# A change to a kernel

A Trainium2 kernel in Tile for eight cores. Each change is traced through the code before it is run; then its result is given, and at the end why.

## The reference

~~~python
import numpy as np
import jax
import jax.numpy as jnp
def _softmax(x, axis=-1):
    return jax.nn.softmax(x, axis=axis)
def _gelu(x):
    return jax.nn.gelu(x, approximate=True)
def _silu(x):
    return jax.nn.silu(x)
def _sigmoid(x):
    return jax.nn.sigmoid(x)
def _layernorm(x, axis=-1, eps=1e-05):
    m = jnp.mean(x, axis=axis, keepdims=True)
    v = jnp.var(x, axis=axis, keepdims=True)
    return (x - m) / jnp.sqrt(v + eps)
def _scatter_add(tgt, idx, src, axis=0):
    return tgt.at[idx].add(src)
def _segment_sum(src, seg, n):
    return jax.ops.segment_sum(src, seg, n)
kernel_name = 'mk_seq_preln_d1_jaxref_r4_d5dede'
def setup_float32(seed: int=0):
    np.random.seed(seed)
    _w = jnp.asarray
    def _L0_attn_setup():
        import math
        import jax, jax.numpy as jnp
        import numpy as np
        D_MODEL = 256
        N_HEADS = 16
        HEAD_DIM = D_MODEL // N_HEADS
        B, L = (1, 1024)
        def _slopes(n_heads):
            ratio = 2.0 ** (-8.0 / n_heads)
            return jnp.asarray([ratio ** (i + 1) for i in range(n_heads)], dtype=jnp.float32)
        key = jax.random.key(0)
        ks = jax.random.split(key, 5)
        scale = 1.0 / math.sqrt(D_MODEL)
        return {'x': jax.random.normal(ks[0], (B, L, D_MODEL), dtype=jnp.float32), 'q_w': jax.random.normal(ks[1], (D_MODEL, D_MODEL), dtype=jnp.float32) * scale, 'k_w': jax.random.normal(ks[2], (D_MODEL, D_MODEL), dtype=jnp.float32) * scale, 'v_w': jax.random.normal(ks[3], (D_MODEL, D_MODEL), dtype=jnp.float32) * scale, 'o_w': jax.random.normal(ks[4], (D_MODEL, D_MODEL), dtype=jnp.float32) * scale}
    _L0_attn_in = _L0_attn_setup()
    def _L0_ffn_setup():
        import jax, jax.numpy as jnp
        import numpy as np
        B, S, D, F, E = (8, 256, 256, 1024, 8)
        EPS = 1e-05
        key = jax.random.key(0)
        ks = jax.random.split(key, 4)
        s = 0.02
        return {'input_features': jax.random.normal(ks[0], (B, S, D), jnp.float32), 'centroids': jax.random.normal(ks[1], (E, D), jnp.float32) * 0.1, 'ln_g': jnp.ones((E, D), jnp.float32), 'ln_b': jnp.zeros((E, D), jnp.float32), 'w1': jax.random.normal(ks[2], (E, D, F), jnp.float32) * s, 'b1': jnp.zeros((E, F), jnp.float32), 'w2': jax.random.normal(ks[3], (E, F, D), jnp.float32) * s, 'b2': jnp.zeros((E, D), jnp.float32)}
    _L0_ffn_in = _L0_ffn_setup()
    _d = {'L0_attn_x': _L0_attn_in['x'], 'L0_attn_q_w': _L0_attn_in['q_w'], 'L0_attn_k_w': _L0_attn_in['k_w'], 'L0_attn_v_w': _L0_attn_in['v_w'], 'L0_attn_o_w': _L0_attn_in['o_w'], 'L0_ffn_centroids': _L0_ffn_in['centroids'], 'L0_ffn_ln_g': _L0_ffn_in['ln_g'], 'L0_ffn_ln_b': _L0_ffn_in['ln_b'], 'L0_ffn_w1': _L0_ffn_in['w1'], 'L0_ffn_b1': _L0_ffn_in['b1'], 'L0_ffn_w2': _L0_ffn_in['w2'], 'L0_ffn_b2': _L0_ffn_in['b2']}
    _x0 = _d['L0_attn_x']
    _d['L0_attn_x'] = jax.random.normal(jax.random.fold_in(jax.random.key(0), 1), (4, 1024, 256), dtype=_x0.dtype)
    del _x0
    return _d
def reference_float32(L0_attn_x, L0_attn_q_w, L0_attn_k_w, L0_attn_v_w, L0_attn_o_w, L0_ffn_centroids, L0_ffn_ln_g, L0_ffn_ln_b, L0_ffn_w1, L0_ffn_b1, L0_ffn_w2, L0_ffn_b2):
    def _L0_attn_ref(x, q_w, k_w, v_w, o_w):
        import math
        import jax, jax.numpy as jnp
        import numpy as np
        D_MODEL = 256
        N_HEADS = 16
        HEAD_DIM = D_MODEL // N_HEADS
        B, L = (1, 1024)
        def _slopes(n_heads):
            ratio = 2.0 ** (-8.0 / n_heads)
            return jnp.asarray([ratio ** (i + 1) for i in range(n_heads)], dtype=jnp.float32)
        b, l, _ = x.shape
        def proj(w):
            return (x @ w).reshape(b, l, N_HEADS, HEAD_DIM).transpose(0, 2, 1, 3)
        q, k, v = (proj(q_w), proj(k_w), proj(v_w))
        scale = math.sqrt(HEAD_DIM)
        scores = jnp.einsum('bhid,bhjd->bhij', q, k) / scale
        pos = jnp.arange(l)
        distance = jnp.abs(pos[None, :] - pos[:, None]).astype(jnp.float32)
        alibi = -distance[None, :, :] * _slopes(N_HEADS)[:, None, None]
        scores = scores + alibi[None]
        causal = pos[None, :] <= pos[:, None]
        scores = jnp.where(causal[None, None], scores, -jnp.inf)
        attn = jax.nn.softmax(scores, axis=-1)
        out = jnp.einsum('bhij,bhjd->bhid', attn, v)
        out = out.transpose(0, 2, 1, 3).reshape(b, l, D_MODEL)
        return out @ o_w
    def _L0_ffn_ref(input_features, centroids, ln_g, ln_b, w1, b1, w2, b2):
        import jax, jax.numpy as jnp
        import numpy as np
        B, S, D, F, E = (8, 256, 256, 1024, 8)
        EPS = 1e-05
        x = input_features.reshape(-1, D)
        aff = jax.lax.stop_gradient(x @ centroids.T)
        eid = jnp.argmax(aff, axis=-1)
        alpha = jax.nn.sigmoid(jnp.sum(x * centroids[eid], axis=-1, keepdims=True))
        mu = jnp.mean(x, axis=-1, keepdims=True)
        var = jnp.mean((x - mu) ** 2, axis=-1, keepdims=True)
        xn = (x - mu) * jax.lax.rsqrt(var + EPS)
        xln = xn * ln_g[eid] + ln_b[eid]
        onehot = jax.nn.one_hot(eid, E, dtype=x.dtype)
        ffn = jnp.zeros_like(x)
        for e in range(E):
            h = jax.nn.relu(xln @ w1[e] + b1[e])
            ffn = ffn + onehot[:, e:e + 1] * (h @ w2[e] + b2[e])
        out = x + alpha * ffn
        return out.reshape(input_features.shape)
    x = L0_attn_x
    x = x + _L0_attn_ref(_layernorm(x, axis=-1), L0_attn_q_w, L0_attn_k_w, L0_attn_v_w, L0_attn_o_w)
    x = x + _L0_ffn_ref(_layernorm(x, axis=-1), L0_ffn_centroids, L0_ffn_ln_g, L0_ffn_ln_b, L0_ffn_w1, L0_ffn_b1, L0_ffn_w2, L0_ffn_b2)
    return x
_drawn_inputs = setup_float32
def setup_float32(seed=0):
    import zlib
    import numpy as np
    out = dict(_drawn_inputs(seed))
    spreads = {'L0_ffn_ln_g': (1.0, 0.6),
     'L0_ffn_ln_b': (0.0, 0.8),
     'L0_ffn_b1': (0.0, 0.41),
     'L0_ffn_b2': (0.0, 0.1)}
    factors = {}
    for name, (base, spread) in spreads.items():
        noise = np.random.default_rng([zlib.crc32(name.encode()), seed]).standard_normal(out[name].shape)
        drawn = base * np.exp(spread * noise) if base else spread * noise
        out[name] = jnp.asarray(drawn.astype(out[name].dtype))
    for name, factor in factors.items():
        out[name] = (out[name] * factor).astype(out[name].dtype)
    return out
def setup_inputs():
    return {k: jnp.asarray(v).astype(jnp.bfloat16) for k, v in setup_float32(0).items()}
def reference(**inputs):
    out = reference_float32(**{k: v.astype(jnp.float32) for k, v in inputs.items()})
    return jax.tree.map(lambda v: v.astype(jnp.bfloat16), out)
~~~

## The kernel

This version passes the check below.

~~~python
import numpy as np
import ml_dtypes
import concourse.bass as bass
import concourse.tile as tile
from concourse import mybir
BF = mybir.dt.bfloat16
F32 = mybir.dt.float32
I16 = mybir.dt.int16
U32 = mybir.dt.uint32
A = mybir.ActivationFunctionType
OP = mybir.AluOpType
AX = mybir.AxisListType
EPS = 1e-5
SEGS = ((0, 2), (2, 4))
NH = 16
CAP = 64
def input_shard_spec():
    return {"L0_attn_x": (("core_a", "core_b"), None, None)}
def _bf(a):
    return np.asarray(a, dtype=np.float32).astype(ml_dtypes.bfloat16)
def _const_tables():
    ident = np.eye(128, dtype=np.float32)
    upper = np.triu(np.ones((128, 128), np.float32), 1)
    ones = np.ones((128, 128), np.float32)
    base = np.tile(np.arange(8, dtype=np.float32) * (CAP / 128.0), (128, 2))
    kaux = np.zeros((128, 1024), np.float32)
    k = np.arange(1024)
    for i in range(4):
        kaux[32 * i + 16] = (k // 128) * 128
        kaux[32 * i + 17] = (k // 128) * 128
        kaux[32 * i + 18] = k % 128
        kaux[32 * i + 19] = k % 128
        kaux[32 * i + 20] = 1.0
    ratio = 2.0 ** (-8.0 / NH)
    qtab = np.zeros((2, 1024), np.float32)
    qtab[0, 0:512] = 1.0
    qtab[1, 0:512] = 2 * np.arange(512) + 64
    for h in range(NH):
        s = np.float32(4.0 * ratio ** (h + 1))
        hi = np.float32(_bf(s))
        lo = np.float32(_bf(s - hi))
        r = 512 + 32 * h
        qtab[0, r + 16 : r + 20] = [hi, lo, hi, lo]
        qtab[1, r + 20] = -s
    main = np.concatenate([ident, upper, ones, base], axis=1)
    kl = np.arange(128)[:, None]
    jj = np.arange(64)[None, :]
    mask = np.stack([(kl <= 2 * jj + c).astype(np.float32) for c in range(2)])
    iota = np.tile(np.arange(8 * CAP, dtype=np.int16), (128, 1))
    return _bf(main), _bf(kaux), _bf(qtab), _bf(mask), iota
def kernel(tc, ins, outs):
    nc = tc.nc
    V, S, T, G = nc.vector, nc.scalar, nc.tensor, nc.gpsimd
    x = ins["L0_attn_x"]
    out = outs[0]
    main_np, kaux_np, qtab_np, mask_np, iota_np = _const_tables()
    main_d = nc.inline_tensor(main_np, name="c_main")
    kaux_d = nc.inline_tensor(kaux_np, name="c_kaux")
    qtab_d = nc.inline_tensor(qtab_np, name="c_qtab")
    mask_d = nc.inline_tensor(mask_np, name="c_mask")
    iota_d = nc.inline_tensor(iota_np, name="c_iota")
    S.preload_act_table_set("natural_log_exp_and_others")
    par_t = T.snap(T.partition_id() % 2)
    par_s = nc.sync.snap(nc.sync.partition_id() % 2)
    with (
        tc.tile_pool(name="cst", bufs=1) as cp,
        tc.tile_pool(name="wk", bufs=2) as wp,
        tc.tile_pool(name="ps", bufs=2, space=bass.MemoryType.PSUM) as pp,
    ):
        def pm():
            return pp.tile([128, 512], F32, name="m", tag="m", bufs=2)
        def pb():
            return pp.tile([128, 2, 512], F32, name="s", tag="s", bufs=3)
        xt = cp.tile([128, 8, 256], BF, name="xt")
        xr = x[0].rearrange("(n p) d -> p n d", p=128)
        wqn = cp.tile([128, 2, 256], BF, name="wqn")
        wkn = cp.tile([128, 2, 256], BF, name="wkn")
        wv = cp.tile([128, 2, 256], BF, name="wv")
        cm = cp.tile([128, main_np.shape[1]], BF, name="cm")
        kaux = cp.tile([128, 1024], BF, name="kaux")
        qtab = cp.tile([128, 1024], BF, name="qtab")
        G.memset(qtab[:], 0.0)
        nc.sync.dma_start(xt[:, 0:2], xr[:, 0:2])
        nc.scalar.dma_start(wkn[:], ins["L0_attn_k_w"].rearrange("(a p) n -> p a n", p=128))
        nc.sync.dma_start(xt[:, 2:4], xr[:, 2:4])
        nc.scalar.dma_start(cm[:], main_d[:, :])
        nc.sync.dma_start(kaux[:], kaux_d[:, :])
        nc.scalar.dma_start(wqn[:], ins["L0_attn_q_w"].rearrange("(a p) n -> p a n", p=128))
        nc.sync.dma_start(xt[:, 4:8], xr[:, 4:8])
        nc.sync.dma_start(qtab[0:2], qtab_d[:, :])
        nc.sync.dma_start(wv[:], ins["L0_attn_v_w"].rearrange("(a p) n -> p a n", p=128))
        mask = cp.tile([128, 64], BF, name="mask")
        nc.sync.dma_start(mask[:], mask_d[bass.ds(par_s, 1)].rearrange("c p j -> p (c j)"))
        xo = cp.tile([128, 4, 256], BF, name="xo")
        nc.sync.dma_start(xo[:], x[0].rearrange("(n p c) d -> p n c d", p=128, c=2)[:, :, bass.ds(par_s, 1), :].rearrange("p n c d -> p n (c d)"))
        ow = cp.tile([128, 2, 256], BF, name="ow")
        nc.sync.dma_start(ow[:], ins["L0_attn_o_w"].rearrange("(a p) n -> p a n", p=128))
        cent = cp.tile([8, 256], BF, name="cent")
        nc.sync.dma_start(cent[:], ins["L0_ffn_centroids"][:, :])
        gb = cp.tile([8, 2, 256], BF, name="gb")
        nc.sync.dma_start(gb[:, 0], ins["L0_ffn_ln_g"][:, :])
        nc.sync.dma_start(gb[:, 1], ins["L0_ffn_ln_b"][:, :])
        b1n = cp.tile([64, 128], BF, name="b1n")
        nc.sync.dma_start(b1n[:], ins["L0_ffn_b1"].rearrange("e (a p) -> (e a) p", p=128))
        iota = cp.tile([128, 8 * CAP], I16, name="iota")
        nc.sync.dma_start(iota[:], iota_d[:, :])
        b2r = cp.tile([128, 4, 256], BF, name="b2r")
        for hf in range(2):
            src = ins["L0_ffn_b2"].rearrange("(s h) d -> h s d", h=2)[hf : hf + 1]
            nc.sync.dma_start(b2r[64 * hf : 64 * hf + 64], src.broadcast_to([64, 4, 256]))
        w1 = cp.tile([128, 8, 2, 1024], BF, name="w1")
        w2 = cp.tile([128, 8, 8, 256], BF, name="w2")
        for e in range(0, 8, 2):
            nc.sync.dma_start(w1[:, e : e + 2], ins["L0_ffn_w1"][e : e + 2].rearrange("e (a p) f -> p e a f", p=128))
            nc.sync.dma_start(w2[:, e : e + 2], ins["L0_ffn_w2"][e : e + 2].rearrange("e (a p) d -> p e a d", p=128))
        ident = cm[:, 0:128]
        upper = cm[:, 128:256]
        ones = cm[:, 256:384]
        base2 = cm[:, 384:400]
        eps = cp.tile([128, 1], F32, name="eps")
        G.memset(eps[:], EPS)
        eps2 = cp.tile([128, 1], F32, name="eps2")
        G.memset(eps2[:], EPS * EPS)
        zer = cp.tile([128, 272], BF, name="zer")
        V.memset(zer[:], 0.0)
        wq = cp.tile([128, 2, 16, 32], BF, name="wq")
        wk = cp.tile([128, 2, 16, 32], BF, name="wk")
        va = cp.tile([128, 8, 16, 17], BF, name="va")
        NPD = 8
        pds = [cp.tile([128, 2, 512], BF, name=f"pd{i}") for i in range(NPD)]
        xn = cp.tile([128, 8, 256], BF, name="xn")
        xnT = [cp.tile([128, 2, 256], BF, name=f"xnT{q}") for q in range(4)]
        KT = cp.tile([128, 4, 1024], BF, name="KT")
        QT = cp.tile([128, 4, 512], BF, name="QT")
        lns = {}
        def ln(q):
            mv = wp.tile([128, 2, 2], F32, name="mv", bufs=4)
            rs = wp.tile([128, 2], F32, name="rs", bufs=4)
            st = wp.tile([128, 2, 6], F32, name="st")
            for n in range(2):
                V.bn_stats(st[:, n], xt[:, 2 * q + n])
            for n in range(2):
                V.bn_aggr(mv[:, n], st[:, n])
            lns[q] = (mv, rs)
        def lnr(q):
            mv, rs = lns[q]
            S.activation(rs[:], mv[:, :, 1], A.Ln, bias=eps[:])
            S.activation(rs[:], rs[:], A.Exp, scale=-0.5)
        def ln2(q):
            mv, rs = lns[q]
            if q == 0:
                for n in range(2):
                    V.tensor_scalar(xn[:, 2 * q + n], xt[:, 2 * q + n], mv[:, n, 0:1], rs[:, n : n + 1], OP.subtract, OP.mult)
                return
            nm = wp.tile([128, 2], F32, name="nm", bufs=4)
            G.tensor_tensor(nm[:], mv[:, :, 0], rs[:], OP.mult)
            G.tensor_scalar(nm[:], nm[:], -1.0, 0.0, OP.mult, OP.add)
            for n in range(2):
                G.tensor_scalar(xn[:, 2 * q + n], xt[:, 2 * q + n], rs[:, n : n + 1], nm[:, n : n + 1], OP.mult, OP.add)
        def tr_q(q):
            pt = pm()[:].bitcast(BF)[:, 0:512].rearrange("p (a n t) -> p a n t", a=2, n=2)
            for n in range(2):
                for d in range(2):
                    T.transpose(pt[:, d, n], xn[:, 2 * q + n, 128 * d : 128 * d + 128], ident)
            dst = xnT[q][:].rearrange("p a (n t) -> p a n t", n=2)
            if q == 0:
                V.tensor_copy(dst, pt[:])
            else:
                S.copy(dst, pt[:])
        def k_q(q):
            ts = slice(256 * q, 256 * q + 256)
            pk = pb()
            for g2 in range(2):
                for gg in range(2):
                    g = 2 * g2 + gg
                    for d in range(2):
                        T.matmul(pk[:, g2, 256 * gg : 256 * gg + 256], lhsT=wk[:, d, 4 * g : 4 * g + 4].rearrange("p h r -> p (h r)"), rhs=xnT[q][:, d], start=d == 0, stop=d == 1)
            V.tensor_tensor(KT[:, :, ts], pk[:].rearrange("p b (g t) -> p (b g) t", g=2), kaux[:, ts].unsqueeze(1).broadcast_to([128, 4, 256]), OP.add)
        def q_q(q):
            ts = slice(256 * q, 256 * q + 256)
            js = slice(128 * q, 128 * q + 128)
            pq = pb()[:, 0].rearrange("p (g t) -> p g t", g=4)
            for g in range(4):
                for d in range(2):
                    rhs = xnT[q][:, d].rearrange("p (j c) -> p c j", c=2)[:, bass.ds(par_t, 1), :].rearrange("p c j -> p (c j)")
                    T.matmul(pq[:, g], lhsT=wq[:, d, 4 * g : 4 * g + 4].rearrange("p h r -> p (h r)"), rhs=rhs, start=d == 0, stop=False)
                T.matmul(pq[:, g], lhsT=qtab[:, 512 + 128 * g : 640 + 128 * g], rhs=qtab[:, js], start=False, stop=True)
            S.copy(QT[:, :, js], pq[:])
        def v_q(q):
            pv = pm()
            pv = pv[:].rearrange("p (n t) -> p n t", n=2)
            for nn in range(2):
                n = 2 * q + nn
                for d in range(2):
                    T.matmul(pv[:, nn], lhsT=xnT[q][:, d, 128 * nn : 128 * nn + 128], rhs=wv[:, d], start=d == 0, stop=d == 1)
            S.copy(va[:, 2 * q : 2 * q + 2, :, 0:16], pv[:].rearrange("p n (h r) -> p n h r", h=16))
        xoT = cp.tile([128, 2, 512], BF, name="xoT")
        cT = cp.tile([128, 2, 2, 8], BF, name="cT")
        gbT = cp.tile([128, 2, 2, 8], BF, name="gbT")
        b1T = cp.tile([128, 8, 8], F32, name="b1T")
        rO = cp.tile([128, 2, 264], BF, name="rO")
        rX = cp.tile([128, 2, 264], BF, name="rX")
        ocl = cp.tile([128, 2, 8], BF, name="ocl")
        def pre_gen():
            cmean = cp.tile([8, 1], F32, name="cmean")
            V.reduce_sum(cmean[:], cent[:], axis=AX.X)
            V.tensor_scalar_mul(cmean[:], cmean[:], 1.0 / 256.0)
            cc = cp.tile([8, 256], F32, name="cc")
            V.tensor_scalar(cc[:], cent[:], cmean[:], None, OP.subtract)
            chl = cp.tile([8, 2, 256], BF, name="chl")
            V.tensor_copy(chl[:, 0], cc[:])
            V.tensor_tensor(chl[:, 1], cc[:], chl[:, 0], OP.subtract)
            yield 0
            pt = pm()[:].bitcast(BF)
            for i in range(2):
                for d in range(2):
                    T.transpose(pt[:, 16 * i + 8 * d : 16 * i + 8 * d + 8], chl[:, i, 128 * d : 128 * d + 128], ident[0:8, 0:8])
                    T.transpose(pt[:, 32 + 16 * i + 8 * d : 32 + 16 * i + 8 * d + 8], gb[:, i, 128 * d : 128 * d + 128], ident[0:8, 0:8])
            T.transpose(pt[:, 64:128], b1n[:], ident[0:64, 0:64])
            V.tensor_copy(cT[:].rearrange("p i d e -> p (i d e)"), pt[:, 0:32])
            V.tensor_copy(gbT[:].rearrange("p i d e -> p (i d e)"), pt[:, 32:64])
            V.tensor_copy(b1T[:].rearrange("p e a -> p (e a)"), pt[:, 64:128])
            yield 400
            pt = pm()[:].bitcast(BF).rearrange("p (a n t) -> p a n t", a=2, n=4)
            for a in range(2):
                for d in range(2):
                    T.transpose(pt[:, a, d], ow[:, a, 128 * d : 128 * d + 128], ident)
            owT = cp.tile([128, 2, 2, 128], BF, name="owT")
            V.tensor_copy(owT[:], pt[:, :, 0:2])
            yield 300
            poc = pm()
            for a in range(2):
                for q, (d, i) in enumerate(((0, 0), (0, 1), (1, 0), (1, 1))):
                    T.matmul(poc[:, 8 * a : 8 * a + 8], lhsT=owT[:, a, d], rhs=cT[:, i, d], start=q == 0, stop=q == 3)
            V.tensor_copy(rO[:, :, 256:264], poc[:, 0:16].rearrange("p (a e) -> p a e", a=2))
            V.tensor_tensor(ocl[:], poc[:, 0:16].rearrange("p (a e) -> p a e", a=2), rO[:, :, 256:264], OP.subtract)
            V.tensor_copy(rO[:, :, 0:256], ow[:])
            V.tensor_copy(rX[:, :, 256:264], cT[:, 0])
            yield 300
            pt = pm()[:].bitcast(BF).rearrange("p (a n t) -> p a n t", a=2, n=4)
            for n in range(4):
                for d in range(2):
                    T.transpose(pt[:, d, n], xo[:, n, 128 * d : 128 * d + 128], ident)
            V.tensor_copy(xoT[:].rearrange("p a (n t) -> p a n t", n=4), pt[:])
            yield 600
        accs = {}
        ons = {}
        x1s = {}
        def waves(qc):
            blocks = list(range(2 * qc))
            out_ = []
            for g in range(4):
                out_.append((qc, g, True, blocks[:2]))
                rest = blocks[2:]
                for i in range(0, len(rest), 4):
                    out_.append((qc, g, False, rest[i : i + 4]))
            return out_
        state = dict(u=0, kv=0, ln=None)
        def s_wave(w):
            qc, g, diag, blks = w
            j0 = 128 * qc
            pieces = []
            col = 0
            if diag:
                pieces = [(2 * qc + 1, j0 + 64, 64, 0), (2 * qc, j0, 128, 64)]
                col = 192
            for kb in blks:
                pieces.append((kb, j0, 128, col))
                col += 128
            ps = [pb(), pb()]
            for kb, jq, n, c0 in pieces:
                for i in range(4):
                    rows = slice(32 * i, 32 * i + 32)
                    T.matmul(ps[i // 2][:, i % 2, c0 : c0 + n], lhsT=KT[rows, g, 128 * kb : 128 * kb + 128], rhs=QT[rows, g, jq : jq + n], start=True, stop=True)
            return dict(w=w, ps=ps, pieces=pieces, col=col)
        def exp_wave(r):
            qc, g, diag, blks = r["w"]
            r["P"] = []
            for i in range(2):
                if diag:
                    pt_ = pds[state["u"] % NPD]
                    state["u"] += 1
                    off = 64
                else:
                    pt_ = wp.tile([128, 2, 512], BF, name="pf", bufs=6)
                    off = 0
                S.activation(pt_[:, :, off : off + r["col"]], r["ps"][i][:, :, 0 : r["col"]], A.Exp, scale=0.25)
                if diag:
                    mk = pt_[:, :, 64:192].rearrange("p h (r j) -> p h r j", r=2)
                    eng = V if (qc == 0 and i == 1) else G
                    eng.tensor_tensor(mk, mk, mask[:].unsqueeze(1).unsqueeze(1).broadcast_to([128, 2, 2, 64]), OP.mult)
                r["P"].append(pt_)
            r["off"] = off
        oTs = {}
        def pv_group(rs, extra):
            qc, g = rs[0]["w"][0], rs[0]["w"][1]
            acc = pm()
            T.matmul(acc[:, 0:68], lhsT=zer[:, 0:128], rhs=zer[:, 0:68], start=True, stop=False, skip_group_check=True)
            av = acc[:, 0:68].rearrange("p (h r) -> p h r", r=17)
            for r in rs:
                for i in range(4):
                    todo = [(kb, c0 + r["off"]) for kb, jq, n, c0 in r["pieces"]]
                    if r["w"][2]:
                        todo[0] = (todo[0][0], 0)
                    for kb, c0 in reversed(todo):
                        T.matmul(av[:, i], lhsT=r["P"][i // 2][:, i % 2, c0 : c0 + 128], rhs=va[:, kb, 4 * g + i], start=False, stop=False, skip_group_check=True)
            for i in range(extra):
                T.matmul(acc[:, 0:272], lhsT=zer[:, 0:128], rhs=zer[:], start=False, stop=False, skip_group_check=True)
            if g == 0:
                ons[qc] = wp.tile([128, 16, 16], BF, name="on")
                oTs[qc] = wp.tile([128, 2, 128], BF, name="oT")
            rec = wp.tile([128, 4], F32, name="rec")
            V.reciprocal(rec[:], av[:, :, 16])
            V.tensor_tensor(ons[qc][:, 4 * g : 4 * g + 4], av[:, :, 0:16], rec[:].unsqueeze(2).broadcast_to([128, 4, 16]), OP.mult)
        def otr(qc, a, on_act):
            pt = pm()[:].bitcast(BF)[:, 0:128]
            onf = ons[qc][:].rearrange("p h r -> p (h r)")
            T.transpose(pt, onf[:, 128 * a : 128 * a + 128], ident)
            if on_act:
                S.copy(oTs[qc][:, a], pt)
            else:
                V.tensor_copy(oTs[qc][:, a], pt)
        def project(qc):
            oT = oTs[qc]
            x1 = pm()
            js = slice(128 * qc, 128 * qc + 128)
            for a in range(2):
                T.matmul(x1[:, 0:264], lhsT=xoT[:, a, js], rhs=rX[:, a], start=a == 0, stop=False, skip_group_check=True)
                T.matmul(x1[:, 256:264], lhsT=xoT[:, a, js], rhs=cT[:, 1, a], start=False, stop=False, skip_group_check=True)
            for a in range(2):
                T.matmul(x1[:, 0:264], lhsT=oT[:, a], rhs=rO[:, a], start=False, stop=False, skip_group_check=True)
                T.matmul(x1[:, 256:264], lhsT=oT[:, a], rhs=ocl[:, a], start=False, stop=a == 1, skip_group_check=True)
            x1b = wp.tile([128, 264], F32, name="x1b", bufs=4)
            V.tensor_copy(x1b[:], x1[:, 0:264])
            x1s[qc] = x1b
        def g_otr(qc, a):
            otr(qc, a, False)
            yield 100
        def g_proj(qc):
            yield from g_otr(qc, 1)
            project(qc)
            yield 500
            route1(qc, qc // 2)
            yield 0
        mxs = {}
        def route1(qc, k):
            if k not in mxs:
                mx = wp.tile([128, 2, 8], F32, name="mx")
                ix = wp.tile([128, 2, 8], U32, name="ix")
                oh = wp.tile([128, 2, 8], BF, name="oh")
                mv = wp.tile([128, 2, 2], F32, name="mv2")
                mxs[k] = (mx, ix, oh, mv)
            mx, ix, oh, mv = mxs[k]
            c = qc % 2
            V.max_with_indices(mx[:, c], ix[:, c], x1s[qc][:, 256:264])
            V.tensor_scalar(oh[:, c], iota[:, 0:8], ix[:, c, 0:1], None, OP.is_equal)
            st = wp.tile([128, 6], F32, name="st2")
            V.bn_stats(st[:], x1s[qc][:, 0:256])
            V.bn_aggr(mv[:, c], st[:])
        obs = {}
        def moe_gen(k, tail):
            nq = 2
            mx, ix, oh, mv = mxs[k]
            xs = [x1s[2 * k], x1s[2 * k + 1]]
            def bank():
                return pb()[:, 0] if tail else pm()[:]
            pr = bank()
            T.matmul(pr[:, 0 : 8 * nq], lhsT=ones, rhs=base2[:, 0 : 8 * nq], start=True, stop=False, skip_group_check=True)
            for c in range(nq):
                T.matmul(pr[:, 8 * c : 8 * c + 8], lhsT=upper, rhs=oh[:, c], start=False, stop=False, skip_group_check=True)
                for c2 in range(c):
                    T.matmul(pr[:, 8 * c : 8 * c + 8], lhsT=ones, rhs=oh[:, c2], start=False, stop=False, skip_group_check=True)
            rr = wp.tile([128, 2, nq], F32, name="rr")
            S.activation(rr[:, 0], mv[:, :, 1], A.Ln, bias=eps[:])
            S.activation(rr[:, 1], mv[:, :, 1], A.Ln, bias=eps2[:], scale=1.0 + EPS)
            S.activation(rr[:], rr[:], A.Exp, scale=-0.5)
            sl = wp.tile([128, nq, 8], F32, name="sl")
            V.tensor_tensor(sl[:], pr[:, 0 : 8 * nq].rearrange("p (c e) -> p c e", c=nq), oh[:], OP.mult)
            slot = wp.tile([128, nq], F32, name="slot")
            V.reduce_sum(slot[:], sl[:], axis=AX.X)
            yield 200
            perm = wp.tile([128, nq, 8 * CAP], BF, name="perm")
            for c in range(nq):
                V.tensor_scalar(perm[:, c], iota[:], slot[:, c : c + 1], None, OP.is_equal)
            xn2 = wp.tile([128, nq, 256], BF, name="xn2")
            for c in range(nq):
                V.tensor_scalar(xn2[:, c], xs[c][:, 0:256], mv[:, c, 0:1], rr[:, 1, c : c + 1], OP.subtract, OP.mult)
            yield 0
            ns = 8 * CAP // 128
            xg = wp.tile([128, 2, 8, CAP], BF, name="xg")
            for d in range(2):
                pg = bank()
                for c in range(nq):
                    T.matmul(pg[:], lhsT=xn2[:, c, 128 * d : 128 * d + 128], rhs=perm[:, c], start=c == 0, stop=c == nq - 1)
                pgv = pg[:].rearrange("p (e t) -> p e t", e=8)
                xt_ = wp.tile([128, 8, CAP], BF, name="xgt")
                V.tensor_tensor(xt_[:], pgv, gbT[:, 0, d].unsqueeze(2).broadcast_to([128, 8, CAP]), OP.mult)
                (V if tail else G).tensor_tensor(xg[:, d], xt_[:], gbT[:, 1, d].unsqueeze(2).broadcast_to([128, 8, CAP]), OP.add)
                yield 560
            pT = wp.tile([128, ns, nq, 128], BF, name="pT")
            bs = wp.tile([128, nq, 256], F32, name="bs")
            al = wp.tile([128, nq], F32, name="al")
            ysb = wp.tile([128, ns, 256], BF, name="ysb")
            hsb = {}
            def misc():
                pt = bank().bitcast(BF).rearrange("p (s c t) -> p s c t", s=ns, c=1024 // 128 // ns)
                for s in range(ns):
                    for c in range(nq):
                        T.transpose(pt[:, s, c], perm[:, c, 128 * s : 128 * s + 128], ident)
                if tail:
                    S.copy(pT[:], pt[:, :, 0:nq])
                else:
                    V.tensor_copy(pT[:], pt[:, :, 0:nq])
            def misc2():
                mr = wp.tile([128, nq], F32, name="mr")
                V.tensor_tensor(mr[:], mv[:, :, 0], rr[:, 0], OP.mult)
                r1p = wp.tile([128, nq], F32, name="r1p")
                V.tensor_scalar_add(r1p[:], rr[:, 0], 1.0)
                for c in range(nq):
                    V.tensor_scalar(bs[:, c], xs[c][:, 0:256], r1p[:, c : c + 1], mr[:, c : c + 1], OP.mult, OP.subtract)
                V.tensor_tensor(al[:], mx[:, :, 0], rr[:, 0], OP.mult)
                S.activation(al[:], al[:], A.Exp, scale=-1.0)
                V.tensor_scalar(al[:], al[:], 1e30, 1.0, OP.min, OP.add)
                V.reciprocal(al[:], al[:])
            def s1(e):
                phv = bank().rearrange("p (a t) -> p a t", a=8)
                for a in range(8):
                    for d in range(2):
                        T.matmul(phv[:, a], lhsT=w1[:, e, d, 128 * a : 128 * a + 128], rhs=xg[:, d, e], start=d == 0, stop=d == 1)
                hb = wp.tile([128, 8, CAP], BF, name="hb")
                V.tensor_tensor(hb[:], phv[:], b1T[:, e].unsqueeze(2).broadcast_to([128, 8, CAP]), OP.add)
                hr = wp.tile([128, 8, CAP], BF, name="hr", bufs=5)
                if tail:
                    S.activation(hr[:], hb[:], A.Relu)
                else:
                    V.tensor_scalar_max(hr[:], hb[:], 0.0)
                hsb[e] = hr
            def s2(s):
                py = bank()
                for a in range(8):
                    for i in range(2):
                        T.matmul(py[64 * i : 64 * i + 64, 0:256], lhsT=hsb[2 * s + i][:, a], rhs=w2[:, 2 * s + i, a], start=a == 0, stop=a == 7)
                V.tensor_tensor(ysb[:, s], py[:, 0:256], b2r[:, s], OP.add)
            s1(0)
            yield 530
            s1(1)
            yield 530
            misc()
            yield 500
            for s in range(ns):
                if s + 1 < ns:
                    s1(2 * s + 2)
                    yield 530
                    s1(2 * s + 3)
                    yield 530
                if s == 0:
                    misc2()
                s2(s)
                yield 1100
            ob = wp.tile([128, nq, 256], BF, name="ob")
            for c in range(nq):
                pf = bank()
                for s in range(ns):
                    T.matmul(pf[:, 0:256], lhsT=pT[:, s, c], rhs=ysb[:, s], start=s == 0, stop=s == ns - 1)
                V.scalar_tensor_tensor(ob[:, c], pf[:, 0:256], al[:, c : c + 1], bs[:, c], OP.mult, OP.add)
                yield 550
            obs[k] = ob
        def send(qcs, ob):
            nq = len(qcs)
            ev = cp.tile([128, 8, nq * 256], BF, name=f"ev{qcs[0]}")
            with tc.collective(replica_groups=[list(range(8))], shared_outs=[ev[:]], sems=1) as ccx:
                (recv,) = ccx.sems
                ccx.remote_dma_broadcast_einops(ev[:], ob[:].rearrange("p c d -> p (c d)"), remote_sem=recv, repeat="R p f -> S p R f")
                ccx.wait_inc(recv, 16, acquire=[ev[:]])
            dst = out.rearrange("b (n p c) d -> b c p n d", p=128, c=2)
            for r in range(8):
                nc.sync.dma_start(dst[r // 2, r % 2, :, qcs[0] : qcs[0] + nq], ev[:, r].rearrange("p (n d) -> p n d", n=nq))
        queue = []
        hi = []
        def step():
            for q in (hi, queue):
                while q:
                    try:
                        return next(q[0])
                    except StopIteration:
                        q.pop(0)
            return None
        def drain():
            while step() is not None:
                pass
        ET = mybir.EngineType
        with tc.manual_schedule(engines={ET.PE, ET.Activation, ET.DVE, ET.Pool}):
            V.memset(wk[:], 0.0)
            V.memset(wq[:], 0.0)
            V.memset(va[:, :, :, 16], 1.0)
            wu = pb()
            def warm(n):
                for i in range(n):
                    T.matmul(wu[:, 0, 0:272], lhsT=zer[:, 0:128], rhs=zer[:], start=True, stop=True)
            warm(13)
            G.tensor_copy(wk[:, :, :, 0:16], wkn[:].rearrange("p a (h r) -> p a h r", r=16))
            G.tensor_copy(wq[:, :, :, 0:16], wqn[:].rearrange("p a (h r) -> p a h r", r=16))
            ln(0)
            lnr(0)
            ln(1)
            lnr(1)
            ln2(0)
            tr_q(0)
            warm(4)
            ln2(1)
            ln(2)
            ln(3)
            lnr(2)
            ln2(2)
            k_q(0)
            tr_q(1)
            lnr(3)
            ln2(3)
            for i in range(NPD):
                G.memset(pds[i][:, :, 0:64], 0.0)
            G.memset(rX[:], 0.0)
            for a in range(2):
                G.tensor_copy(rX[:, a, 128 * a : 128 * a + 128], ident)
            q_q(0)
            v_q(0)
            k_q(1)
            tr_q(2)
            pre = pre_gen()
            next(pre)
            q_q(1)
            v_q(1)
            k_q(2)
            tr_q(3)
            q_q(2)
            v_q(2)
            next(pre)
            k_q(3)
            next(pre)
            q_q(3)
            v_q(3)
            next(pre)
            next(pre)
            allw = [w for qc in range(4) for w in waves(qc)]
            nw = len(allw)
            def dur(w):
                return 2 * (60 + 1.67 * ((192 if w[2] else 0) + 128 * len(w[3])))
            def scost(w):
                return 216 + 0.51 * ((192 if w[2] else 0) + 128 * len(w[3]))
            def pcost(w):
                return 100 * ((2 if w[2] else 0) + len(w[3]))
            recs = {0: s_wave(allw[0])}
            credit = 0.0
            STRETCH = 1.1
            def fill():
                nonlocal credit
                while credit > 0:
                    c = step()
                    if c is None:
                        credit = 0.0
                    else:
                        credit -= max(c, 100)
                    return
            groups = {}
            for t, w in enumerate(allw):
                groups.setdefault((w[0], w[1]), []).append(t)
            todo_g = list(groups.items())
            def do_group(t):
                nonlocal credit
                if not todo_g or todo_g[0][1][-1] > t - 2:
                    return
                (qc, g), ts = todo_g.pop(0)
                pv_group([recs[i] for i in ts], (1, 4, 0, 0)[qc])
                credit -= sum(pcost(allw[i]) for i in ts)
                if g == 1:
                    hi.append(g_otr(qc, 0))
                if g == 3 and qc < 3:
                    hi.append(g_proj(qc))
                    if qc == 1:
                        queue.append(moe_gen(0, False))
            for t in range(nw):
                exp_wave(recs[t])
                w = allw[t]
                D = STRETCH * dur(w)
                credit = max(min(credit, 0), -800)
                do_group(t)
                credit += D / 2
                fill()
                if t + 1 < nw:
                    recs[t + 1] = s_wave(allw[t + 1])
                    credit -= scost(allw[t + 1])
                credit += D / 2
                fill()
            while todo_g:
                do_group(nw + 8)
            drain()
            send([0, 1], obs[0])
        with tc.manual_schedule(engines={ET.PE, ET.Activation, ET.DVE, ET.Pool}):
            queue.append(g_proj(3))
            drain()
            queue.append(moe_gen(1, True))
            drain()
        send([2, 3], obs[1])
~~~

## The check

Each version is built for the chip and then run in the instruction-level simulator with its race detector on. The run must end, and the outputs must be finite and agree with the reference within bounds. A version can fail by a data race, a semaphore race, a deadlock, NaN or inf, wrong values, a read of memory that it has not written, or a refusal by the build. The simulator fills memory that was never written with NaN and refuses most reads of bytes that still belong to an earlier tile. Tile gives a tile its slot at its first write; tiles of one tag take their slots in the order in which the code first writes them, while other ready work may be reordered; a deadlock over slots is found when the kernel is built.

## Change 1, to the kernel above

~~~diff
--- before.py
+++ after.py
@@ -127,7 +127,8 @@
         wk = cp.tile([128, 2, 16, 32], BF, name="wk")
         va = cp.tile([128, 8, 16, 17], BF, name="va")
         NPD = 8
-        pds = [cp.tile([128, 2, 512], BF, name=f"pd{i}") for i in range(NPD)]
+        pda = cp.tile([128, NPD, 2, 512], BF, name="pda")
+        pds = [pda[:, i] for i in range(NPD)]
         xn = cp.tile([128, 8, 256], BF, name="xn")
         xnT = [cp.tile([128, 2, 256], BF, name=f"xnT{q}") for q in range(4)]
         KT = cp.tile([128, 4, 1024], BF, name="KT")
@@ -256,7 +257,7 @@
                     out_.append((qc, g, False, rest[i : i + 4]))
             return out_
         state = dict(u=0, kv=0, ln=None)
-        def s_wave(w):
+        def s_wave(w, nwarm=0):
             qc, g, diag, blks = w
             j0 = 128 * qc
             pieces = []
@@ -268,6 +269,8 @@
                 pieces.append((kb, j0, 128, col))
                 col += 128
             ps = [pb(), pb()]
+            for i in range(nwarm):
+                T.matmul(ps[0][:, 0, 0:272], lhsT=zer[:, 0:128], rhs=zer[:], start=True, stop=True)
             for kb, jq, n, c0 in pieces:
                 for i in range(4):
                     rows = slice(32 * i, 32 * i + 32)
@@ -493,11 +496,12 @@
             V.memset(wk[:], 0.0)
             V.memset(wq[:], 0.0)
             V.memset(va[:, :, :, 16], 1.0)
+            V.memset(pda[:, :, :, 0:64], 0.0)
             wu = pb()
             def warm(n):
                 for i in range(n):
                     T.matmul(wu[:, 0, 0:272], lhsT=zer[:, 0:128], rhs=zer[:], start=True, stop=True)
-            warm(13)
+            warm(15)
             G.tensor_copy(wk[:, :, :, 0:16], wkn[:].rearrange("p a (h r) -> p a h r", r=16))
             G.tensor_copy(wq[:, :, :, 0:16], wqn[:].rearrange("p a (h r) -> p a h r", r=16))
             ln(0)
@@ -516,49 +520,58 @@
             tr_q(1)
             lnr(3)
             ln2(3)
-            for i in range(NPD):
-                G.memset(pds[i][:, :, 0:64], 0.0)
             G.memset(rX[:], 0.0)
             for a in range(2):
                 G.tensor_copy(rX[:, a, 128 * a : 128 * a + 128], ident)
             q_q(0)
             v_q(0)
+            allw = [w for qc in range(4) for w in waves(qc)]
+            nw = len(allw)
+            recs = {}
             k_q(1)
+            recs[0] = s_wave(allw[0])
             tr_q(2)
+            exp_wave(recs[0])
             pre = pre_gen()
             next(pre)
             q_q(1)
+            recs[1] = s_wave(allw[1])
             v_q(1)
+            exp_wave(recs[1])
             k_q(2)
             tr_q(3)
+            recs[2] = s_wave(allw[2])
+            exp_wave(recs[2])
             q_q(2)
             v_q(2)
             next(pre)
+            recs[3] = s_wave(allw[3])
+            exp_wave(recs[3])
             k_q(3)
             next(pre)
             q_q(3)
             v_q(3)
             next(pre)
+            recs[4] = s_wave(allw[4])
             next(pre)
-            allw = [w for qc in range(4) for w in waves(qc)]
-            nw = len(allw)
             def dur(w):
                 return 2 * (60 + 1.67 * ((192 if w[2] else 0) + 128 * len(w[3])))
             def scost(w):
                 return 216 + 0.51 * ((192 if w[2] else 0) + 128 * len(w[3]))
             def pcost(w):
                 return 100 * ((2 if w[2] else 0) + len(w[3]))
-            recs = {0: s_wave(allw[0])}
             credit = 0.0
             STRETCH = 1.1
+            cols = 0
             def fill():
-                nonlocal credit
+                nonlocal credit, cols
                 while credit > 0:
                     c = step()
                     if c is None:
                         credit = 0.0
                     else:
                         credit -= max(c, 100)
+                        cols += 1.9 * c if c > 300 else 0
                     return
             groups = {}
             for t, w in enumerate(allw):
@@ -569,7 +582,7 @@
                 if not todo_g or todo_g[0][1][-1] > t - 2:
                     return
                 (qc, g), ts = todo_g.pop(0)
-                pv_group([recs[i] for i in ts], (1, 4, 0, 0)[qc])
+                pv_group([recs[i] for i in ts], 0)
                 credit -= sum(pcost(allw[i]) for i in ts)
                 if g == 1:
                     hi.append(g_otr(qc, 0))
@@ -577,7 +590,7 @@
                     hi.append(g_proj(qc))
                     if qc == 1:
                         queue.append(moe_gen(0, False))
-            for t in range(nw):
+            for t in range(4, nw):
                 exp_wave(recs[t])
                 w = allw[t]
                 D = STRETCH * dur(w)
@@ -586,7 +599,9 @@
                 credit += D / 2
                 fill()
                 if t + 1 < nw:
-                    recs[t + 1] = s_wave(allw[t + 1])
+                    n = max(0, min(5, int((1500 - cols) / 272)))
+                    recs[t + 1] = s_wave(allw[t + 1], n)
+                    cols = max(-800, cols + 272 * n - 900)
                     credit -= scost(allw[t + 1])
                 credit += D / 2
                 fill()
~~~

### Trace

1. Hunks, in diff order.
 - `pda` replaces eight `pd{i}` tiles; `pds[i]` becomes the view `pda[:, i]`.
 - `s_wave` gains `nwarm` matmuls into `ps[0]`, bank 0, columns 0:272 (tag `s`, three slots of two banks).
 - `V.memset(pda[:, :, :, 0:64], 0.0)` is added; `warm(13)` becomes 15.
 - The Pool memsets of `pds` go.
 - `s_wave` 0..4 and `exp_wave` 0..3 move up among the projections.
 - `cols` is added to `fill`.
 - `extra` becomes 0.
 - The main loop starts at `t = 4`, with `n` warm matmuls per later wave.

2. `pda` space and indexing. Eight tiles of 2*512*2 = 2048 bytes were 16384 bytes per partition; `pda` is 8*2048 = 16384. `pt_[:, :, off : off + r["col"]]` on `pda[:, i]` is still a 3-D view [128, 2, cols], and `r["P"][i // 2][:, i % 2, ...]` still selects one head.

3. Zero columns. Does every `P` tile get 0:64 zeroed before `pv_group` reads from column 0? `pda[:, :, :, 0:64]` covers all eight tiles and both heads, and is traced on DVE before every wave. `exp_wave` writes from column 64 up, so the zeros persist. The removed Pool memsets wrote the same bytes.

4. Inputs of the early waves. `waves(0)` yields four diagonal waves with no blocks, using KT columns 0:256 and QT columns 0:128. Both are written by `k_q(0)` and `q_q(0)`, traced before `recs[0]`. Wave 4 is (qc 1, g 0), with key blocks 3, 2, 0, 1 (KT 0:512) and QT 128:256; `k_q(1)` and `q_q(1)` come before it. `va` is read only by `pv_group`, later.

5. Slots of tag `s`, in first-write order: wu 1, k0 2, q0 3, k1 1, wave 0 in 2 and 3, q1 1, wave 1 in 2 and 3, k2 1, wave 2 in 2 and 3, q2 1, wave 3 in 2 and 3, k3 1, q3 2, wave 4 in 3 and 1. Could one wait on a reader traced later? Wave 1 needs `exp_wave(recs[0])`, traced earlier; k3 needs the q2 copy; q3 needs exp 3; wave 4 needs exp 3 and the k3 add. Each reader is traced before the next owner's first matmul, so no cycle appears. Wave 5 takes 2 and 3: the q3 copy and exp 4 both precede it.

6. Warm matmuls inside `s_wave`. They write `ps[0][:, 0, 0:272]` with `start=True, stop=True` and are followed by score matmuls with `start=True` in that bank. By the Trainium skill's PSUM page, a starting matmul clears the bank's written bits and overwrites its outputs, so nothing accumulates. `exp_wave` reads `0 : r["col"]`, all of it written by the pieces (192, or 448 with two blocks). The four row tiles i = 0..3 go to four different banks. The warm matmul precedes the piece matmuls on TensorE and spans all rows.

7. `cols` and `extra`. `cols` is bound in `kernel` before `fill` declares it nonlocal; `range(0)` is legal. At `t = 4` with cols 0, n = min(5, int(1500/272)) = 5, an integer.

8. Reuse of `pds`. `pt_ = pds[state["u"] % NPD]` advances twice per diagonal wave, so eight tiles hold four waves. The early calls run u from 0 to 7: wave 0 in `pds[0]`, `pds[1]`; wave 1 in 2, 3; wave 2 in 4, 5; wave 3 in 6, 7. No `do_group` call, and hence no `pv_group`, is traced among them. Who reads wave 0 before u wraps?

9. First trip of the loop, `t = 4`. The line order is `exp_wave(recs[t])`, then `do_group(t)`. Wave 4 is diagonal, so u = 8 and 9 give `pds[0]` and `pds[1]`: columns 64:512 are overwritten and 64:192 masked. Then `do_group(4)` tests 0 > 2, which is false, and pops group (0, 0). `pv_group([recs[0]], 0)` reads `r["P"]`, which is `pds[0]` and `pds[1]`, at columns 0:128 and 128:256. Those now hold wave 4's exponentials for queries 128..255 against key blocks 3 and 2, yet they multiply `va[:, 1]` and `va[:, 0]`. In the old loop wave 0's group was popped at t = 2, two trips before exp 4.

10. Could dependency tracking save the old data? `pds` views are fixed bytes of one tile, not slots that rotate. Tracking orders the PE read after the ScalarE and Pool writes traced before it, so the read deterministically sees wave 4. It is therefore neither a race nor a stale-tile read.

11. Following trips. At t = 5, exp 5 takes `pds[2..3]` before group 1 reads wave 1 there; t = 6 and t = 7 do the same for groups 2 and 3. All 16 heads of qc = 0 are wrong. At t = 8, wave 8 is (qc 2, g 0, diagonal), u = 16 and 17, `pds[0..1]`, and group 4 (wave 4) is popped after it: wrong again. Wave 9 is not diagonal, so at t = 9 group 5 reads `pds[2..3]` before wave 10 refills them, and the lag is recovered there.

12. Size of the error. The overwritten weights keep the ALiBi shape and causal mask, so the sums in column 16 stay positive and `V.reciprocal` stays finite. The content scores q·k/4 belong to other tokens, so the softmax weights differ by order-one factors over all of qc = 0, a quarter of this core's queries. The error enters the residual and then the argmax over experts, which can route rows elsewhere. The check's exact bounds are not printed; an error this broad far exceeds bf16 rounding.

13. Weighing. The slot order, the warm matmuls, the memset and the space total close. The one fault is certain on every schedule: four diagonal waves fill all eight `pds` tiles before any group is consumed, and exp 4 overwrites wave 0 just before its read. The forecast is a run that ends, with finite but wrong outputs.

Verdict before the run: it gives wrong values (chance of passing: 4 in 100).

### Result

The version gave wrong values.

~~~text
AssertionError: relative error 1.988145e-01 > 2e-2
assert 0.19881446589399965 < 0.02
~~~

## Trying a fix

Steps 8 to 11 found it: at `t = 4`, `exp_wave` refills `pds[0]` and `pds[1]` before group 0 reads them, giving relative error 1.988145e-01 against the 2e-2 bound. Each pop must precede the wave; two more buffers, 4096 bytes, would strain SBUF.

~~~diff
--- before.py
+++ after.py
@@ -592,9 +592,9 @@
                         queue.append(moe_gen(0, False))
             for t in range(4, nw):
-                exp_wave(recs[t])
                 w = allw[t]
                 D = STRETCH * dur(w)
                 credit = max(min(credit, 0), -800)
                 do_group(t)
+                exp_wave(recs[t])
                 credit += D / 2
                 fill()
~~~

Groups 0 to 3 now read before waves 4 to 7 refill their buffers, and group 4 before wave 8. Group 5 is popped at `t = 9`, before wave 10. From `t = 4`, `exp_wave` issues only ScalarE and Pool work while `do_group` issues TensorE and VectorE work, so each engine keeps its order and no space is added. The new wait of exp 4 on group 0 points backwards, so no cycle is expected. A hidden numeric fault is the remaining risk. Chance of passing: 93 in 100.

The patched version passed the check.

The pass confirms that reading wave 0's tiles before wave 4 refills them removes the wrong values; the patched version was not run on a chip. The patch cures the fault and keeps every hunk of the change. Exp 4 now waits for group 0's matmuls, an order that the eight buffers require. "Each pop must precede the wave" is too wide: only trips 4 to 8 need it. "Would strain SBUF" was not tested. No other place needs mending.

## Why change 1 failed

The deciding rule comes from the code: the `pds` views are fixed bytes of `pda`, which `state["u"] % NPD` rotates by hand. A read traced after a refill is ordered after it, so it gets the new values, and no race is reported. A chip would compute the same wrong values (not run).

Before the change the loop began at t = 0, so group 0 was popped at t = 2, before exp 4.

The trace in hindsight. The forecast was right, and by the real cause. Step 8 raised the deciding question, and step 9 followed it to the line order of `exp_wave(recs[t])` and `do_group(t)`; step 11's extra loss of group 4 at t = 8 also holds. The widths in step 6 (192, or 448 with two blocks) are those of diagonal waves; the others read 256 or 512 columns, also all written by their pieces. Step 12 left the check's bound open, and the message gives it. The patched version passes with the warm matmuls, the memset and the early waves of the change still in place, which fits steps 3 to 6.

To carry over. When a software-pipelined loop's first trips are peeled off, check that the consumers of those trips were peeled too: count the producers issued before the first consumer and compare with the depth of any hand-rotated buffer such as `pds`.
